# A change to a kernel

A Trainium2 kernel in raw Bass. Each change is traced through the code before it is run; then its result is given, and at the end why.

## The inputs

From the reference program:

~~~python
kernel_name = 'mk_adaln_ffn_d1_seqx_r8_192d27'
_drawn_inputs = setup_inputs
def setup_inputs(seed: int=0):
    np.random.seed(seed)
    _w = jnp.asarray
    def _rec_inputs():
        import jax
        import jax.numpy as jnp
        _rk = jax.random.key(seed)
        x = -7.109e-05 + 0.9999 * jax.random.normal(jax.random.fold_in(_rk, 1), (32, 32, 256), jnp.float32)
        _lenS = 32 - jax.random.randint(jax.random.fold_in(_rk, 7), (32,), 0, max(1, 32 // 4) + 1, jnp.int32)
        _lenS2 = 32 - jax.random.randint(jax.random.fold_in(_rk, 8), (32,), 0, max(1, 32 // 4) + 1, jnp.int32)
        itok_B_1_198 = jax.random.randint(jax.random.fold_in(_rk, 11), (32,), 1, 199, jnp.int32)
        return (x, itok_B_1_198)
    x, itok_B_1_198 = _rec_inputs()
    def _L0_cond_setup():
        import jax, jax.numpy as jnp
        import numpy as np
        B, C, T = (128, 32, 256)
        S, D = (200, 32)
        key = jax.random.key(seed)
        k1, k2, k3 = jax.random.split(key, 3)
        x = jax.random.normal(k1, (B, C, T), dtype=jnp.float32)
        conditions = jax.random.randint(k2, (B,), 0, S, dtype=jnp.int64)
        weights = jax.random.normal(k3, (S, C, D), dtype=jnp.float32) / jnp.sqrt(jnp.float32(C))
        return {'x': x, 'conditions': conditions, 'weights': weights}
    _L0_cond_all = _L0_cond_setup()
    _L0_cond_in = {k: v for k, v in _L0_cond_all.items() if k in ('weights',)}
    del _L0_cond_all
    def _L0_ffn_setup():
        import jax, jax.numpy as jnp
        import numpy as np
        H = 256
        E = 64
        I = 64
        SI = 64
        TOP_K = 8
        B, T = (2, 64)
        key = jax.random.key(seed)
        ks = jax.random.split(key, 8)
        s = 0.02
        return {'h': jax.random.normal(ks[0], (B, T, H), jnp.float32), 'gate_w': jax.random.normal(ks[1], (E, H), jnp.float32) * s, 'gu_w': jax.random.normal(ks[2], (E, 2 * I, H), jnp.float32) * s, 'dp_w': jax.random.normal(ks[3], (E, H, I), jnp.float32) * s, 'sh_gate_w': jax.random.normal(ks[4], (SI, H), jnp.float32) * s, 'sh_up_w': jax.random.normal(ks[5], (SI, H), jnp.float32) * s, 'sh_down_w': jax.random.normal(ks[6], (H, SI), jnp.float32) * s, 'sh_gate1_w': jax.random.normal(ks[7], (1, H), jnp.float32) * s}
    _L0_ffn_all = _L0_ffn_setup()
    _L0_ffn_in = {k: v for k, v in _L0_ffn_all.items() if k in ('gate_w', 'gu_w', 'dp_w', 'sh_gate_w', 'sh_up_w', 'sh_down_w', 'sh_gate1_w')}
    del _L0_ffn_all
    return {'x': x, 'itok_B_1_198': itok_B_1_198, 'L0_cond_weights': _L0_cond_in['weights'], 'L0_ffn_gate_w': _L0_ffn_in['gate_w'], 'L0_ffn_gu_w': _L0_ffn_in['gu_w'], 'L0_ffn_dp_w': _L0_ffn_in['dp_w'], 'L0_ffn_sh_gate_w': _L0_ffn_in['sh_gate_w'], 'L0_ffn_sh_up_w': _L0_ffn_in['sh_up_w'], 'L0_ffn_sh_down_w': _L0_ffn_in['sh_down_w'], 'L0_ffn_sh_gate1_w': _L0_ffn_in['sh_gate1_w']}
def setup_inputs(seed=0):
    import zlib
    import numpy as np
    out = dict(_drawn_inputs(seed))
    spreads = {}
    factors = {'L0_cond_weights': 8.0,
     'L0_ffn_gate_w': 8.0,
     'L0_ffn_gu_w': 8.0,
     'L0_ffn_dp_w': 8.0,
     'L0_ffn_sh_gate_w': 8.0,
     'L0_ffn_sh_up_w': 8.0,
     'L0_ffn_sh_down_w': 8.0,
     'L0_ffn_sh_gate1_w': 8.0}
    for name, (base, spread) in spreads.items():
        noise = np.random.default_rng([zlib.crc32(name.encode()), seed]).standard_normal(out[name].shape)
        drawn = base * np.exp(spread * noise) if base else spread * noise
        out[name] = jnp.asarray(drawn.astype(out[name].dtype))
    for name, factor in factors.items():
        out[name] = (out[name] * factor).astype(out[name].dtype)
    return out
~~~

## The kernel

This version passes the check below. Lines that stand in the diff are not repeated here, as marked.

~~~python
from contextlib import ExitStack
import concourse.bass as bass
from concourse import mybir
BATCH, CHAN, TIME = 32, 32, 256
STATES, COND = 200, 32
TOKENS = BATCH * COND
HALF = TOKENS // 2
KC = TIME // 128
EXPERTS, INNER, TOP = 64, 64, 8
PAIRS = EXPERTS // 2
# ... lines 11 to 17 stand in the diff
    f32, f32r, i32 = mybir.dt.float32, mybir.dt.float32r, mybir.dt.int32
    ALU = mybir.AluOpType
    ACT = mybir.ActivationFunctionType
    AX = mybir.AxisListType
    routing_dram = nc.dram_tensor("routing_dram", (EXPERTS + 1, TOKENS), f32, kind="Internal").ap()
    ctx = ExitStack()
    with ctx:
        def sb(name, shape, dt=f32):
            return ctx.enter_context(nc.sbuf_tensor(name, shape, dt))
        def ps(name, shape, dt=f32):
            return ctx.enter_context(nc.psum_tensor(name, shape, dt))
        def sem(name):
            return ctx.enter_context(nc.semaphore(name))
        x_sb = sb("x_sb", [128, GROUPS, TIME])
        itok_sb = sb("itok_sb", [128, GROUPS], i32)
        chan_of_row = sb("chan_of_row", [128, 1])
        clamped = sb("clamped", [128, GROUPS])
        table_row = sb("table_row", [128, GROUPS], i32)
        gathered = sb("gathered", [128, GROUPS, COND])
        diag = sb("diag", [128, GROUPS, 128])
        h_hi = sb("h_hi", [128, KC, TOKENS], f32r)
        h_lo = sb("h_lo", [128, KC, TOKENS], f32r)
        rw_raw = sb("rw_raw", [128, KC, LOGITS])
        rw_hi = sb("rw_hi", [128, KC, LOGITS], f32r)
# ... lines 42 to 50 stand in the diff
        gu_raw = sb("gu_raw", [128, 2, KC * 256])
        gu_hi = sb("gu_hi", [128, 2, KC * 256], f32r)
        gu_lo = sb("gu_lo", [128, 2, KC * 256], f32r)
        dp_raw = sb("dp_raw", [128, 2, TIME])
        dp_hi = sb("dp_hi", [128, 2, TIME], f32r)
        dp_lo = sb("dp_lo", [128, 2, TIME], f32r)
        route_bc = sb("route_bc", [128, 2, TOKENS])
        silu_sb = sb("silu_sb", [128, 2, HALF])
        inter = sb("inter", [128, SLOTS, HALF])
        inter_hi = sb("inter_hi", [128, SLOTS, HALF], f32r)
        inter_lo = sb("inter_lo", [128, SLOTS, HALF], f32r)
        xt_sb = sb("xt_sb", [128, KC, TOKENS])
        out_sb = sb("out_sb", [128, KC, TOKENS])
        acc = ps("acc", [128, KC * 2, HALF])
        gate_ps = ps("gate_ps", [128, 2, HALF])
        up_ps = ps("up_ps", [128, 2, HALF])
        itok_in = sem("itok_in")
        x_in = sem("x_in")
        rw_in = sem("rw_in")
        xt_in = sem("xt_in")
# ... lines 71 to 80 stand in the diff
        h_ps_ready = sem("h_ps_ready")
        h_hi_ready = sem("h_hi_ready")
        h_ready = sem("h_ready")
        rw_hi_ready = sem("rw_hi_ready")
        rw_ready = sem("rw_ready")
        logits_ready = sem("logits_ready")
        router_step = sem("router_step")
        shifted_ready = sem("shifted_ready")
        exp_ready = sem("exp_ready")
        route_ready = sem("route_ready")
        route_t_ps_ready = sem("route_t_ps_ready")
        route_t_ready = sem("route_t_ready")
        route_out = sem("route_out")
        gu_hi_ready = sem("gu_hi_ready")
        gu_ready = sem("gu_ready")
        dp_hi_ready = sem("dp_hi_ready")
        dp_ready = sem("dp_ready")
        gate_done = sem("gate_done")
        up_done = sem("up_done")
        silu_done = sem("silu_done")
        gated = sem("gated")
        weighted = sem("weighted")
        inter_hi_ready = sem("inter_hi_ready")
        inter_ready = sem("inter_ready")
        down_done = sem("down_done")
        acc_done = sem("acc_done")
        out_ready = sem("out_ready")
        stored = sem("stored")
# ... lines 109 to 117 stand in the diff
            for p in range(2):
# ... lines 119 to 134 stand in the diff
                    sp.dma_start(gu_raw[:, s, :], gu_w[bass.ds(i * 2 + (s + 2), 1), :, :]
                                 .rearrange("a p n -> (a p) n")).then_inc(gu_in[s], 16)
                    sp.wait_ge(dp_ready, i * 2 + (s + 1))
# ... lines 138 to 144 stand in the diff
            sp.dma_start(dp_raw[:, 0, :], dp_w[PAIRS, :, :]).then_inc(dp_in[0], 16)
            sp.wait_ge(weighted, UNITS - 2)
            sp.dma_start(route_bc[0:64, 0, :], routing_dram[EXPERTS:EXPERTS + 1, :].to_broadcast([64, TOKENS])
                         ).then_inc(route_in[0], 16)
            for n, (half, k) in enumerate([(0, 0), (0, 1), (1, 0), (1, 1)]):
                sp.wait_ge(out_ready, n + 1)
                sp.dma_start(out_t[k * 128:k * 128 + 128, half * HALF:(half + 1) * HALF],
                             out_sb[:, k, half * HALF:(half + 1) * HALF]).then_inc(stored, 16)
            sp.wait_ge(stored, 64)
        @block.gpsimd
        def _(pool):
# ... lines 156 to 183 stand in the diff
                                   route_bc[0:64, 0, half * HALF:(half + 1) * HALF], ALU.mult
# ... lines 185 to 190 stand in the diff
                act.wait_ge(gu_in[s], i * 16 + 16)
                if not first:
                    act.wait_ge(up_done, i * 4 + (2 * s - 2))
                act.activation(gu_hi[:, s, :], gu_raw[:, s, :], ACT.Copy).then_inc(gu_hi_ready, 1)
            def split_dp(i, s, first):
                act.wait_ge(dp_in[s], i * 16 + 16)
                if not first:
                    act.wait_ge(down_done, i * 4 + (2 * s - 2))
                act.activation(dp_hi[:, s, :], dp_raw[:, s, :], ACT.Copy).then_inc(dp_hi_ready, 1)
            def silu(i, j, first):
                act.wait_ge(gate_done, i * 4 + (j + 1))
                if not (first and j < 2):
                    act.wait_ge(gated, i * 4 + (j - 1))
                act.activation(silu_sb[:, j % 2, :], gate_ps[:, j % 2, :], ACT.Silu).then_inc(silu_done, 1)
            def inter_split(i, j, first):
                act.wait_ge(weighted, i * 4 + (j + 1))
                if not first:
# ... lines 208 to 226 stand in the diff
                inter_split(0, j, True)
            split_dp(0, 1, True)
            with act.Fori(1, PAIRS // 2) as i:
                for j in range(SLOTS):
                    silu(i, j, False)
                    if j == 0:
                        inter_split(i - 1, 3, False)
                        split_gu(i, 1, False)
                    if j == 1:
                        inter_split(i, 0, False)
                        split_dp(i, 0, False)
                    if j == 2:
                        inter_split(i, 1, False)
                        split_gu(i + 1, 0, False)
                    if j == 3:
                        inter_split(i, 2, False)
                        split_dp(i, 1, False)
            last = PAIRS // 2
            inter_split(last - 1, 3, False)
            for half in range(2):
                act.wait_ge(gate_done, UNITS + half + 1)
                act.wait_ge(gated, UNITS + half - 1)
                act.activation(silu_sb[0:64, half, :], gate_ps[0:64, half, :], ACT.Silu).then_inc(silu_done, 1)
                if half == 0:
                    split_dp(last, 0, False)
            for half in range(2):
                act.wait_ge(weighted, UNITS + half + 1)
                act.wait_ge(down_done, UNITS + half - 3)
                act.activation(inter_hi[0:64, half, :], inter[0:64, half, :], ACT.Copy).then_inc(inter_hi_ready, 1)
        @block.vector
        def _(dve):
            dve.memset(diag[:, :, :], 0.0).then_inc(diag_zero, 1)
            dve.wait_ge(itok_in, 64)
            dve.tensor_scalar(clamped[:, :], itok_sb[:, :], 0.0, float(STATES - 1), ALU.max, ALU.min
                              ).then_inc(clamp_done, 1)
            dve.wait_ge(clamp_done, 1)
            dve.wait_ge(chan_ready, 4)
            dve.tensor_scalar(table_row[:, :], clamped[:, :], float(CHAN), chan_of_row[:, 0:1], ALU.mult, ALU.add
                              ).then_inc(table_row_ready, 1)
            dve.wait_ge(rw_hi_ready, 1)
# ... lines 267 to 276 stand in the diff
                                  ).then_inc(gu_ready, 1)
            def split_dp(i, s):
                dve.wait_ge(dp_hi_ready, i * 2 + (s + 1))
                dve.tensor_tensor(dp_lo[:, s, :], dp_raw[:, s, :], dp_hi[:, s, :].bitcast(f32), ALU.subtract
                                  ).then_inc(dp_ready, 1)
            def gate(i, j, first):
                dve.wait_ge(silu_done, i * 4 + (j + 1))
                dve.wait_ge(up_done, i * 4 + (j + 1))
                if not first:
                    dve.wait_ge(inter_ready, i * 4 + (j - 3))
                dve.tensor_tensor(inter[:, j, :], silu_sb[:, j % 2, :], up_ps[:, j % 2, :], ALU.mult
                                  ).then_inc(gated, 1)
            def inter_split(i, j):
# ... lines 290 to 355 stand in the diff
                inter_split(0, j)
            split_dp(0, 1)
            with dve.Fori(1, PAIRS // 2) as i:
                for j in range(SLOTS):
                    gate(i, j, False)
                    if j == 0:
                        inter_split(i - 1, 3)
                        split_gu(i, 1)
                    if j == 1:
                        inter_split(i, 0)
                        split_dp(i, 0)
                    if j == 2:
                        inter_split(i, 1)
                        split_gu(i + 1, 0)
                    if j == 3:
                        inter_split(i, 2)
                        split_dp(i, 1)
            last = PAIRS // 2
            inter_split(last - 1, 3)
            for half in range(2):
                dve.wait_ge(silu_done, UNITS + half + 1)
                dve.wait_ge(inter_ready, UNITS + half - 3)
                dve.tensor_tensor(inter[0:64, half, :], silu_sb[0:64, half, :], gate_ps[64:128, half, :], ALU.mult
                                  ).then_inc(gated, 1)
                if half == 0:
                    split_dp(last, 0)
            for half in range(2):
                dve.wait_ge(inter_hi_ready, UNITS + half + 1)
                dve.tensor_tensor(inter_lo[0:64, half, :], inter[0:64, half, :],
                                  inter_hi[0:64, half, :].bitcast(f32), ALU.subtract).then_inc(inter_ready, 1)
            dve.wait_ge(xt_in, 16)
            for n, (half, k) in enumerate([(0, 0), (0, 1), (1, 0), (1, 1)]):
                hs = slice(half * HALF, (half + 1) * HALF)
                dve.wait_ge(acc_done, n + 1)
                dve.tensor_tensor(out_sb[:, k, hs], acc[:, 2 * k + half, :], xt_sb[:, k, hs], ALU.add
                                  ).then_inc(out_ready, 1)
        @block.tensor
        def _(pe):
            def passes(out, w_hi, w_lo, m_hi, m_lo, start, stop):
# ... lines 395 to 411 stand in the diff
                    for k in range(KC):
# ... lines 413 to 431 stand in the diff
                    pe.wait_ge(dp_ready, i * 2 + (s + 1))
                pe.wait_ge(inter_ready, i * 4 + (j + 1))
                for k in range(KC):
                    w = slice(k * 128, k * 128 + 128)
# ... lines 436 to 461 stand in the diff
                pe.wait_ge(gated, UNITS + half - 1)
                for k in range(KC):
                    w = slice(k * 256, k * 256 + 128)
                    n = slice(half * HALF, (half + 1) * HALF)
# ... lines 466 to 473 stand in the diff
                for k in range(KC):
                    w = slice(k * 128, k * 128 + 128)
                    passes(acc[:, 2 * k + half, :], dp_hi[0:64, 0, w], dp_lo[0:64, 0, w],
                           inter_hi[0:64, half, :], inter_lo[0:64, half, :], False, True).then_inc(acc_done, 1)
def kernel(x, itok_B_1_198, L0_cond_weights, L0_ffn_gate_w, L0_ffn_gu_w, L0_ffn_dp_w, L0_ffn_sh_gate_w,
           L0_ffn_sh_up_w, L0_ffn_sh_down_w, L0_ffn_sh_gate1_w):
    import numpy as np
    import concourse.bacc as bacc
    from concourse.bass_utils import run_bass_kernel_spmd
    x, gu, dp = np.asarray(x), np.asarray(L0_ffn_gu_w), np.asarray(L0_ffn_dp_w)
    sh_gate, sh_up, sh_down = map(np.asarray, (L0_ffn_sh_gate_w, L0_ffn_sh_up_w, L0_ffn_sh_down_w))
    f32 = gu.dtype
    gu_all = np.zeros((PAIRS + 1, 128, KC, 2, 128), f32)
    gu_all[:PAIRS] = gu.reshape(PAIRS, 2, 2, INNER, KC, 128).transpose(0, 5, 4, 2, 1, 3).reshape(
        PAIRS, 128, KC, 2, 128)
    gu_all[PAIRS, :, :, 0, :INNER] = sh_gate.reshape(INNER, KC, 128).transpose(2, 1, 0)
    gu_all[PAIRS, :, :, 0, INNER:] = sh_up.reshape(INNER, KC, 128).transpose(2, 1, 0)
    dp_all = np.zeros((PAIRS + 1, 128, TIME), f32)
    dp_all[:PAIRS] = dp.reshape(PAIRS, 2, TIME, INNER).transpose(0, 1, 3, 2).reshape(PAIRS, 128, TIME)
    dp_all[PAIRS, :INNER] = sh_down.T
    router = np.zeros((TIME, LOGITS), f32)
    router[:, :EXPERTS] = np.asarray(L0_ffn_gate_w).T
    router[:, EXPERTS] = np.asarray(L0_ffn_sh_gate1_w)[0]
    arrays = {
        "x": np.ascontiguousarray(x.reshape(BATCH * CHAN, TIME)),
        "x_t": np.ascontiguousarray(x.reshape(TOKENS, TIME).T),
        "itok": np.ascontiguousarray(np.asarray(itok_B_1_198).reshape(GROUPS, 4).T),
        "cond_w": np.ascontiguousarray(np.asarray(L0_cond_weights).reshape(STATES * CHAN, COND)),
        "router_w": router,
        "gu_w": gu_all.reshape(PAIRS + 1, 128, KC * 256),
        "dp_w": dp_all,
    }
    nc = bacc.Bacc("TRN2", target_bir_lowering=False, num_devices=1)
    args = [nc.dram_tensor(f"in_{n}", a.shape, mybir.dt.from_np(a.dtype), kind="ExternalInput").ap()
            for n, a in arrays.items()]
    out = nc.dram_tensor("out_t", (TIME, TOKENS), mybir.dt.from_np(x.dtype), kind="ExternalOutput").ap()
    adaln_moe_kernel(nc, *args, out)
    r = run_bass_kernel_spmd(nc, [{f"in_{n}": a for n, a in arrays.items()}], core_ids=[0])
    return np.ascontiguousarray(r.results[0]["out_t"].T).reshape(x.shape)
~~~

## The check

Each version is built for the chip and then run in the instruction-level simulator with its race detector on. The run must end, and the outputs must be finite and agree with the reference within bounds. A version can fail by a data race, a semaphore race, a deadlock, NaN or inf, wrong values, a read of memory that it has not written, or a refusal by the build. The simulator fills memory that was never written with NaN and refuses most reads of bytes that still belong to an earlier tile. The race detector takes semaphore waits and drains, with what follows from them, as order. Queue order serves between TensorE's matmuls and transposes, except in the row-tile case below; on another engine it does not order a compute instruction's write after an earlier compute instruction's read, whatever the distance. It also counts as data races, when nothing orders them, two engines on one PSUM bank and 32-partition quadrant, reads included; two matmuls from different row tiles of one tiling mode into one bank and quadrant; and two Pool instructions in which different Q7 cores both read or both write the same 16 partitions, the cores being counted from each operand's start partition. A wait on an engine's compute instruction covers its earlier compute instructions. Most reads of SBUF or PSUM bytes last written under another tensor's name are refused, padding included.

## Change 1, to the kernel above

~~~diff
--- before.py
+++ after.py
@@ -11,7 +11,6 @@
 LOGITS = EXPERTS + 2
 BLOCKS = TOKENS // 128
 GROUPS = BATCH * CHAN // 128
-LAG = 3
 SLOTS = 4
 UNITS = 2 * PAIRS
 def adaln_moe_kernel(nc, x, x_t, itok, cond_w, router_w, gu_w, dp_w, out_t):
@@ -42,9 +41,9 @@
         rw_lo = sb("rw_lo", [128, KC, LOGITS], f32r)
         top8 = sb("top8", [128, BLOCKS, TOP])
         shifted = sb("shifted", [128, BLOCKS, 2, EXPERTS])
-        small = sb("small", [128, BLOCKS * TOP + BLOCKS])
-        denom = sb("denom", [128, 2 * BLOCKS])
-        recip = sb("recip", [128, 2 * BLOCKS])
+        small = sb("small", [128, 2, 4 * TOP + 4])
+        denom = sb("denom", [128, 2, 8])
+        recip = sb("recip", [128, 2, 8])
         route = sb("route", [128, BLOCKS, EXPERTS + 1])
         route_t = sb("route_t", [EXPERTS + 1, TOKENS])
         ident = sb("ident", [128, 128])
@@ -71,10 +70,11 @@
         gu_in = [sem(f"gu_in{s}") for s in range(2)]
         dp_in = [sem(f"dp_in{s}") for s in range(2)]
         route_in = [sem(f"route_in{s}") for s in range(2)]
+        route_first_in = [[sem(f"route_first_in{s}{h}") for h in range(2)] for s in range(2)]
         chan_ready = sem("chan_ready")
         clamp_done = sem("clamp_done")
         table_row_ready = sem("table_row_ready")
-        gather_in = sem("gather_in")
+        gather_in = [sem(f"gather_in{h}") for h in range(2)]
         diag_zero = sem("diag_zero")
         diag_ready = sem("diag_ready")
         ident_step = sem("ident_step")
@@ -109,9 +109,8 @@
         block = ctx.enter_context(nc.Block())
         @block.sync
         def _(sp):
-            for j in range(4):
-                sp.dma_start(itok_sb[32 * j:32 * j + 32, :],
-                             itok[j:j + 1, :].to_broadcast([32, GROUPS])
+            for j in range(2):
+                sp.dma_start(itok_sb[32 * j:32 * j + 32, :], itok[j:j + 1, :].to_broadcast([32, GROUPS])
                              ).then_inc(itok_in, 16)
             sp.dma_start(x_sb[:, :, :], x.rearrange("(g p) t -> p g t", p=128)).then_inc(x_in, 16)
             sp.dma_start(rw_raw[:, :, :], router_w.rearrange("(k p) e -> p k e", p=128)).then_inc(rw_in, 16)
@@ -119,16 +118,18 @@
                 sp.dma_start(gu_raw[:, p, :], gu_w[p, :, :]).then_inc(gu_in[p], 16)
                 sp.dma_start(dp_raw[:, p, :], dp_w[p, :, :]).then_inc(dp_in[p], 16)
             sp.dma_start(xt_sb[:, :, :], x_t.rearrange("(k p) n -> p k n", p=128)).then_inc(xt_in, 16)
-            sp.wait_ge(route_t_ready, 2)
-            sp.dma_start(routing_dram, route_t[:, :]).then_inc(route_out, 16)
-            sp.wait_ge(route_out, 16)
-            def load_route(p, s):
+            def load_route(p, s, n, arrived):
                 for e in range(2):
-                    sp.dma_start(route_bc[64 * e:64 * e + 64, s, :],
-                                 routing_dram[bass.ds(p * 2 + e, 1), :].to_broadcast([64, TOKENS])
-                                 ).then_inc(route_in[s], 16)
-            for p in range(2):
-                load_route(p, p)
+                    sp.dma_start(route_bc[64 * e:64 * e + 64, s, n],
+                                 routing_dram[bass.ds(p * 2 + e, 1), n].to_broadcast([64, n.stop - n.start])
+                                 ).then_inc(arrived, 16)
+            for half in range(2):
+                n = slice(half * HALF, (half + 1) * HALF)
+                sp.wait_ge(route_t_ready, half + 1)
+                sp.dma_start(routing_dram[:, n], route_t[:, n]).then_inc(route_out, 16)
+                sp.wait_ge(route_out, 16 * half + 16)
+                for p in range(2):
+                    load_route(p, p, n, route_first_in[p][half])
             with sp.Fori(0, PAIRS // 2 - 1) as i:
                 for s in range(2):
                     sp.wait_ge(gu_ready, i * 2 + (s + 1))
@@ -138,7 +139,7 @@
                     sp.dma_start(dp_raw[:, s, :], dp_w[bass.ds(i * 2 + (s + 2), 1), :, :]
                                  .rearrange("a p n -> (a p) n")).then_inc(dp_in[s], 16)
                     sp.wait_ge(weighted, i * 4 + (2 * s + 2))
-                    load_route(i * 2 + (s + 2), s)
+                    load_route(i * 2 + (s + 2), s, slice(0, TOKENS), route_in[s])
             sp.wait_ge(gu_ready, PAIRS - 1)
             sp.dma_start(gu_raw[:, 0, :], gu_w[PAIRS, :, :]).then_inc(gu_in[0], 16)
             sp.wait_ge(dp_ready, PAIRS - 1)
@@ -156,28 +157,32 @@
             for j in range(4):
                 pool.iota(chan_of_row[32 * j:32 * j + 32, :], pattern=[[0, 1]], base=0, channel_multiplier=1,
                           allow_small_or_imprecise_dtypes=True).then_inc(chan_ready, 1)
+            pool.memset(ident[:, :], 0.0).then_inc(ident_step, 1)
+            pool.wait_ge(ident_step, 1)
+            pool.affine_select(out=ident[:, :], in_=ident[:, :], compare_op=ALU.not_equal, fill=1.0,
+                               base=0, pattern=[[-1, 128]], channel_multiplier=1).then_inc(ident_step, 1)
             pool.wait_ge(table_row_ready, 1)
             for g in range(GROUPS):
                 pool.indirect_dma_start(
                     out=gathered[:, g, :], out_offset=None, in_=cond_w,
                     in_offset=bass.IndirectOffsetOnAxis(ap=table_row[:, g:g + 1], axis=0),
-                    bounds_check=STATES * CHAN - 1, oob_is_err=False).then_inc(gather_in, 16)
-            pool.memset(ident[:, :], 0.0).then_inc(ident_step, 1)
-            pool.wait_ge(ident_step, 1)
-            pool.affine_select(out=ident[:, :], in_=ident[:, :], compare_op=ALU.not_equal, fill=1.0,
-                               base=0, pattern=[[-1, 128]], channel_multiplier=1).then_inc(ident_step, 1)
-            def weight(i, j):
+                    bounds_check=STATES * CHAN - 1, oob_is_err=False).then_inc(gather_in[g // 4], 16)
+            def weight(i, j, first):
                 s, half = j // 2, j % 2
                 pool.wait_ge(gated, i * 4 + (j + 1))
-                if half == 0:
-                    pool.wait_ge(route_in[s], i * 32 + 32)
+                if first:
+                    pool.wait_ge(route_first_in[s][half], 32)
+                elif half == 0:
+                    pool.wait_ge(route_in[s], i * 32)
                 pool.tensor_tensor(inter[:, j, :], inter[:, j, :],
                                    route_bc[:, s, half * HALF:(half + 1) * HALF], ALU.mult
                                    ).then_inc(weighted, 1)
-            with pool.Fori(0, PAIRS // 2) as i:
+            for j in range(SLOTS):
+                weight(0, j, True)
+            with pool.Fori(1, PAIRS // 2) as i:
                 for j in range(SLOTS):
-                    weight(i, j)
-            pool.wait_ge(route_in[0], 16 * PAIRS + 16)
+                    weight(i, j, False)
+            pool.wait_ge(route_in[0], 16 * PAIRS - 16)
             for half in range(2):
                 pool.wait_ge(gated, UNITS + half + 1)
                 pool.tensor_tensor(inter[0:64, half, :], inter[0:64, half, :],
@@ -185,6 +190,9 @@
                                    ).then_inc(weighted, 1)
         @block.scalar
         def _(act):
+            for j in range(2, 4):
+                act.dma_start(itok_sb[32 * j:32 * j + 32, :], itok[j:j + 1, :].to_broadcast([32, GROUPS])
+                              ).then_inc(itok_in, 16)
             act.wait_ge(rw_in, 16)
             act.activation(rw_hi[:, :, :], rw_raw[:, :, :], ACT.Copy).then_inc(rw_hi_ready, 1)
             def split_gu(i, s, first):
@@ -208,19 +216,26 @@
                     act.wait_ge(down_done, i * 4 + (j - 3))
                 act.activation(inter_hi[:, j % SLOTS, :], inter[:, j % SLOTS, :], ACT.Copy
                                ).then_inc(inter_hi_ready, 1)
+            def h_split(half):
+                for k in range(KC):
+                    act.wait_ge(h_ps_ready, 2 * half + k + 1)
+                    act.activation(h_hi[:, k, half * HALF:(half + 1) * HALF], acc[:, 2 * k + half, :], ACT.Copy
+                                   ).then_inc(h_hi_ready, 1)
+            def router_exp(half):
+                act.wait_ge(shifted_ready, half + 1)
+                act.activation(small[:, half, :], small[:, half, :], ACT.Exp).then_inc(exp_ready, 1)
+                act.activation(shifted[:, 4 * half:4 * half + 4, :, :], shifted[:, 4 * half:4 * half + 4, :, :],
+                               ACT.Exp).then_inc(exp_ready, 1)
             split_gu(0, 0, True)
-            for n, (half, k) in enumerate([(0, 0), (0, 1), (1, 0), (1, 1)]):
-                act.wait_ge(h_ps_ready, n + 1)
-                act.activation(h_hi[:, k, half * HALF:(half + 1) * HALF], acc[:, 2 * k + half, :], ACT.Copy
-                               ).then_inc(h_hi_ready, 1)
+            h_split(0)
+            router_exp(0)
+            h_split(1)
+            split_gu(0, 1, True)
             silu(0, 0, True)
-            act.wait_ge(shifted_ready, 2)
-            act.activation(small[:, :], small[:, :], ACT.Exp).then_inc(exp_ready, 1)
-            act.activation(shifted[:, :, :, :], shifted[:, :, :, :], ACT.Exp).then_inc(exp_ready, 1)
-            split_gu(0, 1, True)
+            router_exp(1)
             silu(0, 1, True)
+            silu(0, 2, True)
             split_dp(0, 0, True)
-            silu(0, 2, True)
             silu(0, 3, True)
             split_gu(1, 0, False)
             for j in range(3):
@@ -267,10 +282,17 @@
             dve.tensor_tensor(rw_lo[:, :, :], rw_raw[:, :, :], rw_hi[:, :, :].bitcast(f32), ALU.subtract
                               ).then_inc(rw_ready, 1)
             dve.wait_ge(diag_zero, 1)
-            dve.wait_ge(gather_in, 16 * GROUPS)
-            for j in range(4):
-                r = slice(32 * j, 32 * j + 32)
-                dve.tensor_copy(diag[r, :, 32 * j:32 * j + 32], gathered[r, :, :]).then_inc(diag_ready, 1)
+            def fill_diag(half):
+                dve.wait_ge(gather_in[half], 64)
+                for j in range(4):
+                    r, g = slice(32 * j, 32 * j + 32), slice(4 * half, 4 * half + 4)
+                    dve.tensor_copy(diag[r, g, 32 * j:32 * j + 32], gathered[r, g, :]).then_inc(diag_ready, 1)
+            def h_split(half):
+                hs = slice(half * HALF, (half + 1) * HALF)
+                for k in range(KC):
+                    dve.wait_ge(h_hi_ready, 2 * half + k + 1)
+                    dve.tensor_tensor(h_lo[:, k, hs], acc[:, 2 * k + half, :], h_hi[:, k, hs].bitcast(f32),
+                                      ALU.subtract).then_inc(h_ready, 1)
             def split_gu(i, s):
                 dve.wait_ge(gu_hi_ready, i * 2 + (s + 1))
                 dve.tensor_tensor(gu_lo[:, s, :], gu_raw[:, s, :], gu_hi[:, s, :].bitcast(f32), ALU.subtract
@@ -290,66 +312,66 @@
                 dve.wait_ge(inter_hi_ready, i * 4 + (j + 1))
                 dve.tensor_tensor(inter_lo[:, j, :], inter[:, j, :], inter_hi[:, j, :].bitcast(f32), ALU.subtract
                                   ).then_inc(inter_ready, 1)
-            split_gu(0, 0)
-            for n, (half, k) in enumerate([(0, 0), (0, 1), (1, 0), (1, 1)]):
-                dve.wait_ge(h_hi_ready, n + 1)
-                hs = slice(half * HALF, (half + 1) * HALF)
-                dve.tensor_tensor(h_lo[:, k, hs], acc[:, 2 * k + half, :], h_hi[:, k, hs].bitcast(f32),
-                                  ALU.subtract).then_inc(h_ready, 1)
-            steps = 0
-            bank = [acc[:, half, 0:4 * LOGITS].rearrange("p (b e) -> p b e", b=4) for half in range(2)]
-            for half in range(2):
+            steps = [0]
+            def step(ins):
+                steps[0] += 1
+                ins.then_inc(router_step, 1)
+            def router_shift(half):
+                b4 = slice(4 * half, 4 * half + 4)
+                logits = acc[:, half, 0:4 * LOGITS].rearrange("p (b e) -> p b e", b=4)
                 dve.wait_ge(logits_ready, half + 1)
                 for b in range(4):
-                    steps += 1
-                    dve.max(top8[:, 4 * half + b, :], bank[half][:, b, 0:EXPERTS]).then_inc(router_step, 1)
-            for half in range(2):
-                dve.wait_ge(router_step, 4 * half + 4)
+                    step(dve.max(top8[:, 4 * half + b, :], logits[:, b, 0:EXPERTS]))
+                step(dve.tensor_scalar(small[:, half, 4 * TOP:4 * TOP + 4], logits[:, :, EXPERTS], -1.0, None,
+                                       ALU.mult))
+                dve.wait_ge(router_step, steps[0] - 1)
                 for b in range(4):
-                    steps += 1
-                    dve.match_replace(shifted[:, 4 * half + b, 1, :], top8[:, 4 * half + b, :],
-                                      bank[half][:, b, 0:EXPERTS], -3.0e38).then_inc(router_step, 1)
-            for half in range(2):
+                    step(dve.match_replace(shifted[:, 4 * half + b, 1, :], top8[:, 4 * half + b, :],
+                                           logits[:, b, 0:EXPERTS], -3.0e38))
+                step(dve.tensor_tensor(small[:, half, 0:4 * TOP].rearrange("p (b e) -> p b e", b=4),
+                                       top8[:, b4, :], top8[:, b4, 0:1].to_broadcast([128, 4, TOP]), ALU.subtract))
+                step(dve.tensor_tensor(shifted[:, b4, 0, :], logits[:, :, 0:EXPERTS],
+                                       top8[:, b4, 0:1].to_broadcast([128, 4, EXPERTS]), ALU.subtract))
+                dve.wait_ge(router_step, steps[0])
+                dve.tensor_tensor(shifted[:, b4, 1, :], shifted[:, b4, 1, :],
+                                  top8[:, b4, 0:1].to_broadcast([128, 4, EXPERTS]), ALU.subtract
+                                  ).then_inc(shifted_ready, 1)
+            def router_normalise(half):
                 b4 = slice(4 * half, 4 * half + 4)
-                steps += 1
-                dve.tensor_tensor(shifted[:, b4, 0, :], bank[half][:, :, 0:EXPERTS],
-                                  top8[:, b4, 0:1].to_broadcast([128, 4, EXPERTS]), ALU.subtract
-                                  ).then_inc(router_step, 1)
-                steps += 1
-                dve.tensor_scalar(small[:, BLOCKS * TOP + 4 * half:BLOCKS * TOP + 4 * half + 4],
-                                  bank[half][:, :, EXPERTS], -1.0, None, ALU.mult).then_inc(router_step, 1)
-            steps += 1
-            dve.tensor_tensor(small[:, 0:BLOCKS * TOP].rearrange("p (b e) -> p b e", b=BLOCKS), top8[:, :, :],
-                              top8[:, :, 0:1].to_broadcast([128, BLOCKS, TOP]), ALU.subtract
-                              ).then_inc(router_step, 1)
-            dve.wait_ge(router_step, steps)
-            dve.tensor_tensor(shifted[:, :, 1, :], shifted[:, :, 1, :],
-                              top8[:, :, 0:1].to_broadcast([128, BLOCKS, EXPERTS]), ALU.subtract
-                              ).then_inc(shifted_ready, 2)
-            gate(0, 0, True)
-            dve.wait_ge(exp_ready, 1)
-            dve.tensor_reduce(denom[:, 0:BLOCKS], small[:, 0:BLOCKS * TOP].rearrange("p (b e) -> p b e", b=BLOCKS),
-                              AX.X, ALU.add).then_inc(router_step, 1)
-            dve.tensor_scalar(denom[:, BLOCKS:2 * BLOCKS], small[:, BLOCKS * TOP:BLOCKS * TOP + BLOCKS], 1.0, None,
-                              ALU.add).then_inc(router_step, 1)
-            dve.wait_ge(router_step, steps + 2)
-            dve.reciprocal(recip[:, :], denom[:, :]).then_inc(router_step, 1)
-            dve.wait_ge(exp_ready, 2)
-            dve.tensor_tensor(route[:, :, 0:EXPERTS], shifted[:, :, 0, :], shifted[:, :, 1, :], ALU.subtract
-                              ).then_inc(router_step, 1)
-            dve.wait_ge(router_step, steps + 4)
-            dve.tensor_copy(route[:, :, EXPERTS], recip[:, BLOCKS:2 * BLOCKS]).then_inc(route_ready, 1)
-            dve.tensor_tensor(route[:, :, 0:EXPERTS], route[:, :, 0:EXPERTS],
-                              recip[:, 0:BLOCKS].rearrange("p (b e) -> p b e", e=1)
-                              .to_broadcast([128, BLOCKS, EXPERTS]), ALU.mult).then_inc(route_ready, 1)
-            split_gu(0, 1)
-            gate(0, 1, True)
-            for half in range(2):
+                dve.wait_ge(exp_ready, 2 * half + 1)
+                step(dve.tensor_reduce(denom[:, half, 0:4],
+                                       small[:, half, 0:4 * TOP].rearrange("p (b e) -> p b e", b=4), AX.X, ALU.add))
+                step(dve.tensor_scalar(denom[:, half, 4:8], small[:, half, 4 * TOP:4 * TOP + 4], 1.0, None, ALU.add))
+                dve.wait_ge(router_step, steps[0])
+                step(dve.reciprocal(recip[:, half, :], denom[:, half, :]))
+                dve.wait_ge(exp_ready, 2 * half + 2)
+                step(dve.tensor_tensor(route[:, b4, 0:EXPERTS], shifted[:, b4, 0, :], shifted[:, b4, 1, :],
+                                       ALU.subtract))
+                dve.wait_ge(router_step, steps[0])
+                dve.tensor_copy(route[:, b4, EXPERTS], recip[:, half, 4:8]).then_inc(route_ready, 1)
+                dve.tensor_tensor(route[:, b4, 0:EXPERTS], route[:, b4, 0:EXPERTS],
+                                  recip[:, half, 0:4].rearrange("p (b e) -> p b e", e=1)
+                                  .to_broadcast([128, 4, EXPERTS]), ALU.mult).then_inc(route_ready, 1)
+            def route_t_copy(half):
                 dve.wait_ge(route_t_ps_ready, half + 1)
                 dve.tensor_copy(route_t[:, half * HALF:(half + 1) * HALF], acc[0:EXPERTS + 1, 2 + half, :]
                                 ).then_inc(route_t_ready, 1)
+            split_gu(0, 0)
+            fill_diag(0)
+            h_split(0)
+            fill_diag(1)
+            router_shift(0)
+            h_split(1)
+            router_normalise(0)
+            split_gu(0, 1)
+            gate(0, 0, True)
+            router_shift(1)
+            route_t_copy(0)
+            gate(0, 1, True)
+            router_normalise(1)
+            route_t_copy(1)
+            gate(0, 2, True)
             split_dp(0, 0)
-            gate(0, 2, True)
             gate(0, 3, True)
             split_gu(1, 0)
             for j in range(3):
@@ -395,17 +417,15 @@
                 pe.matmul(out, w_hi, m_hi, start=start, stop=False)
                 pe.matmul(out, w_hi, m_lo, start=False, stop=False)
                 return pe.matmul(out, w_lo, m_hi, start=False, stop=stop)
-            pe.wait_ge(x_in, 16)
-            pe.wait_ge(diag_ready, 4)
-            for half in range(2):
+            def condition(half):
+                pe.wait_ge(diag_ready, 4 * half + 4)
                 for k in range(KC):
                     for g in range(GROUPS // 2):
                         gg = half * (GROUPS // 2) + g
                         mm = pe.matmul(acc[:, 2 * k + half, g * 128:g * 128 + 128],
                                        x_sb[:, gg, k * 128:k * 128 + 128], diag[:, gg, :], start=True, stop=True)
                     mm.then_inc(h_ps_ready, 1)
-            pe.wait_ge(rw_ready, 1)
-            for half in range(2):
+            def logits(half):
                 pe.wait_ge(h_ready, 2 * half + 2)
                 for b in range(4):
                     n = slice((4 * half + b) * 128, (4 * half + b + 1) * 128)
@@ -413,19 +433,27 @@
                         mm = passes(acc[:, half, b * LOGITS:(b + 1) * LOGITS], h_hi[:, k, n], h_lo[:, k, n],
                                     rw_hi[:, k, :], rw_lo[:, k, :], k == 0, k == KC - 1)
                 mm.then_inc(logits_ready, 1)
+            def route_transpose(half):
+                pe.wait_ge(route_ready, 2 * half + 2)
+                for b in range(4):
+                    mm = pe.transpose(acc[0:EXPERTS + 1, 2 + half, b * 128:b * 128 + 128],
+                                      route[:, 4 * half + b, :], ident[:, :])
+                mm.then_inc(route_t_ps_ready, 1)
+            def product(i, j, part, bank, done):
+                s, half = j // 2, j % 2
+                for k in range(KC):
+                    w = slice(k * 256 + part * 128, k * 256 + part * 128 + 128)
+                    n = slice(half * HALF, (half + 1) * HALF)
+                    mm = passes(bank[:, half, :], gu_hi[:, s, w], gu_lo[:, s, w], h_hi[:, k, n], h_lo[:, k, n],
+                                k == 0, k == KC - 1)
+                mm.then_inc(done, 1)
             def gate_up(i, j, first):
-                s, half = j // 2, j % 2
-                if half == 0:
-                    pe.wait_ge(gu_ready, i * 2 + (s + 1))
+                if j % 2 == 0:
+                    pe.wait_ge(gu_ready, i * 2 + (j // 2 + 1))
                 if not (first and j < 2):
                     pe.wait_ge(gated, i * 4 + (j - 1))
-                for part, bank, done in ((0, gate_ps, gate_done), (128, up_ps, up_done)):
-                    for k in range(KC):
-                        w = slice(k * 256 + part, k * 256 + part + 128)
-                        n = slice(half * HALF, (half + 1) * HALF)
-                        mm = passes(bank[:, half, :], gu_hi[:, s, w], gu_lo[:, s, w], h_hi[:, k, n], h_lo[:, k, n],
-                                    k == 0, k == KC - 1)
-                    mm.then_inc(done, 1)
+                product(i, j, 0, gate_ps, gate_done)
+                product(i, j, 1, up_ps, up_done)
             def down(i, j, first):
                 s, half = j // 2, j % 2
                 if half == 0:
@@ -436,26 +464,28 @@
                     mm = passes(acc[:, 2 * k + half, :], dp_hi[:, s, w], dp_lo[:, s, w],
                                 inter_hi[:, j, :], inter_lo[:, j, :], first and s == 0, False)
                 mm.then_inc(down_done, 1)
-            pe.wait_ge(h_ready, 4)
-            for j in range(3):
-                gate_up(0, j, True)
+            pe.wait_ge(x_in, 16)
+            condition(0)
+            pe.wait_ge(rw_ready, 1)
+            logits(0)
+            pe.wait_ge(gu_ready, 1)
+            product(0, 0, 0, gate_ps, gate_done)
+            condition(1)
+            product(0, 0, 1, up_ps, up_done)
+            logits(1)
+            gate_up(0, 1, True)
             pe.wait_ge(ident_step, 2)
-            pe.wait_ge(route_ready, 2)
-            for half in range(2):
-                for b in range(4):
-                    mm = pe.transpose(acc[0:EXPERTS + 1, 2 + half, b * 128:b * 128 + 128],
-                                      route[:, 4 * half + b, :], ident[:, :])
-                mm.then_inc(route_t_ps_ready, 1)
+            route_transpose(0)
+            gate_up(0, 2, True)
+            route_transpose(1)
             gate_up(0, 3, True)
-            down(0, 0, True)
-            first = True
-            for j in (0, 1, 2, 3):
+            for j in range(SLOTS):
                 gate_up(1, j, False)
-                down(0 if j < 3 else 1, (j + 1) % 4, first and j < 3)
+                down(0, j, True)
             with pe.Fori(2, PAIRS // 2) as i:
                 for j in range(SLOTS):
                     gate_up(i, j, False)
-                    down(i - 1 if j < 3 else i, (j + 1) % 4, False)
+                    down(i - 1, j, False)
             last = PAIRS // 2
             pe.wait_ge(gu_ready, PAIRS + 1)
             for half in range(2):
@@ -466,8 +496,9 @@
                     mm = passes(gate_ps[:, half, :], gu_hi[:, 0, w], gu_lo[:, 0, w], h_hi[:, k, n], h_lo[:, k, n],
                                 k == 0, k == KC - 1)
                 mm.then_inc(gate_done, 1)
-                down(last - 1, half + 1, False)
-            down(last - 1, 3, False)
+                down(last - 1, half, False)
+            for j in range(2, SLOTS):
+                down(last - 1, j, False)
             pe.wait_ge(dp_ready, PAIRS + 1)
             for half in range(2):
                 pe.wait_ge(inter_ready, UNITS + half + 1)
~~~

### Trace

1. Hunks in order.
- `LAG` removed; `small` [128,2,36], `denom`/`recip` [128,2,8].
- New `route_first_in[s][h]`, `gather_in[h]`.
- SP: two `itok` loads move to ACT; `routing_dram` store and first `route_bc` loads split per half.
- Pool: `ident` earlier; `weight(0,·)` peeled; `route_in` counts drop by 32.
- ACT, DVE: `h_split` and router split per half and reordered.
- PE: prologue reordered; every `down` now lags a full trip.

Banks: `acc[:, n]` is bank n (512 fp32); `gate_ps`, `up_ps` two banks each. GROUPS = BLOCKS = 8, UNITS = 64.

2. Names and DMA counts. No printed line uses `LAG`; `inter_split` uses `SLOTS`. `itok_in`: four DMAs, wait 64, the full total. `gather_in[g // 4]`: four each, wait 64. `route_out`: wait 16 precedes the second store, then 32. `route_first_in[p][half]`: two DMAs, wait 32. `route_in[s]`: SP trip i adds 32 and feeds Pool trip i+1, which waits 32, ..., 480 at Pool i=15. SP trip i+1 is held by `weighted >= 4(i+1)+2s+2`, after that Pool wait. The shared load makes 496 = `16 * PAIRS - 16`. The Trainium skill (DMA: Bandwidth & Descriptors) warns that only the full count means landed; each wait here is the full count in flight.

3. Engine sequences.
- PE: C0, L0, G00, C1, U00, L1, GU01, T0, GU02, T1, GU03, then (GU1j, D0j).
- ACT: gu00, H0, E0, H1, gu01, S00, E1, S01, S02, dp00, S03, gu10, is00..02, dp01.
- DVE: rw_lo, gu00, F0, h0, F1, RS0, h1, RN0, gu01, g00, RS1, rt0, g01, RN1, rt1, g02, dp00, g03, gu10, is00..02, dp01.

Prologue cycle? F0→C0→H0→h0→L0; F1→C1; RS0→E0; C1→H1→h1→L1; E0→RN0; G00→S00, U00→g00; L1→RS1→E1; RN0→T0→rt0; GU01→S01→g01; GU02 needs `gated` 1; RN1→T1→rt1; S02 needs `gated` 1; GU03 needs `gated` 2. Every producer sits earlier in its own queue than anything that depends back on it, so the prologue runs through.

4. Counter orders. `h_ps_ready`, `h_hi_ready`, `h_ready`: half 0 gives 1,2, half 1 gives 3,4, matching `2*half+k+1`. `diag_ready` 4, 8; `exp_ready` 1..4; `route_ready` 2, 4; `shifted_ready` 1, 2. `gate_done` and `up_done` still rise in (i,j) order. `gu_ready`: gu00, gu01, gu10; GU02 waits 2, GU10 waits 3.

5. Banks 0 and 2 (half 0).
- C0 writes both. ACT reads bank 0 on `h_ps_ready` 1, which is the last k=0 matmul, while PE goes on to bank 2. DVE reads after `h_hi_ready`.
- L0 writes bank 0 after `h_ready` 2, covering both readers.
- RS0 reads bank 0 after `logits_ready` 1; PE next writes gate, up, 1, 3.
- T0 writes bank 2 after `route_ready` 2, later than h0. rt0 reads after `route_t_ps_ready` 1.
- D00 writes 0 and 2 after `inter_ready` 1, a DVE instruction later than RS0 and rt0; a wait covers earlier ones.

6. Banks 1 and 3. C1 is their first access. H1, h1, L1 (`h_ready` 4), RS1 (`logits_ready` 2) chain as above. T1 writes bank 3 after `route_ready` 4, later than h1. D01 is covered by `inter_ready` 1, which follows RS1 and rt1. In `down(0, j, True)`, start holds for s == 0: j=0 opens banks 0,2, j=1 opens 1,3, j=2,3 accumulate. Each of the 64 downs runs once: trip 1 does D0j, trips 2..15 do D1..D14, the tail D15,0..3.

7. Removed `pe.wait_ge(h_ready, 4)`: G00, U00 read half 0 of `h_hi`/`h_lo`, covered by L0's `h_ready` 2; GU01 follows L1's `h_ready` 4. `diag` groups 4..7 written by F1 are disjoint from groups 0..3 read by C0.

8. `router_shift(0)`: steps 1..4 max, 5 the `small[32:36]` write; wait `steps[0]-1` = 4 covers `top8`. Steps 6..9 `match_replace`, 10 `small[0:32]`, 11 `shifted[..,0]`; wait 11, then the in-place subtract signals `shifted_ready`. All 36 `small` columns are written before E0. `router_normalise(0)`: 12, 13, wait 13, reciprocal over 8 written columns (14), route 15, wait 15. Half 1 continues 16..30 on disjoint slices; increments come from one FIFO engine. One PSUM input at most per instruction. `-3e38` through Exp gives 0; the arithmetic is unchanged per block.

9. SP per half: `route_t_ready` 1 covers `route_t[:, 0:512]`; the store writes 65 rows of those columns, `route_out` 16 closes the read-back. Half 1 touches other columns. Runs of 2 KiB, broadcast over 64 partitions. The loop's reload of `route_bc[:, s, :]` waits `weighted >= 2s+2`, after Pool waited both `route_first_in[s][·]`. Closed. The loop's `gu`/`dp` loads start after half 1, which needs only rt1.

10. Does the longer `down` lag deadlock in steady state? PE GU(i,j) needs `gated` 4i+j-1, i.e. g two units back. PE D(i-1,j) needs `inter_ready` 4(i-1)+j+1.
- ACT is(i,0), at j=1, waits `down_done >= 4i-3` = D(i-1,0), issued right after GU(i,0); it needs is(i-1,0), long done.
- ACT is(i-1,3), at j=0, waits 4(i-1) = D(i-2,3), end of trip i-1.
- ACT dp(i,0), at j=1, waits 4i-2 = D(i-1,1), after GU(i,1); GU(i,1) needs g(i-1,3), done. D(i-1,1) needs is(i-1,1), done.
- dp(i,1), at j=3, waits 4i = D(i-1,3), after GU(i,3), which needs g(i,1); D needs is(i-1,3), at trip i j=0. Met.
- gu(i+1,0) waits `up_done` 4i+2; gu(i,1) waits 4i.
With i=1: is(1,0) needs D00, which needs dp00 and is00, both prologue; is00 needs `weighted` 1, from g00 and `route_first_in[0][0]`. GU10 ahead of it needs gu10, placed before is00. D02 needs `dp_ready` 2 from dp01. No cycle appears.

11. Overwrites under the lag. `inter_hi[j]` for (i,j) waits `down_done` = D(i-1,j), its last reader; `inter_lo` follows via `inter_hi_ready`. `dp_hi[0]` waits D(i-1,1), `dp_hi[1]` D(i-1,3), the last readers. The `down` order is unchanged, so these counts keep their meaning.

12. Tail. ACT: is(15,3) waits 60 = D(14,3). Silu half 0, then `split_dp(16,0)` waits 62 = D(15,1), issued after shared half 1, which needs `gated` 64 = g(15,3), done before DVE's tail. D(15,1) needs is(15,1). D(15,3) needs is(15,3). Final copies wait 61, 62, readers of slots 0, 1. Runs to the end.

13. Pool. `ident` follows the four `iota`s on other tensors, same-core partition starts for memset and `affine_select`, joined by `ident_step` 1. The new neighbour pair is the last `iota` (writes `chan_of_row[96:128]`, counted from core 0) and the memset of `ident` (partitions 96.. by cores 6,7). Both write partitions 96–127 with different cores, but of different tensors and bytes; the check names this a data race, which needs the same memory. Previously the indirect DMAs and a `table_row_ready` wait, which follows `chan_ready` 4, ordered the pair; that order is now gone.

14. Weighing. The check's wording counts two Pool instructions in which different cores both write the same 16 partitions, with no byte condition, and it includes read-read pairs, so overlap of bytes may not be needed. Each `iota` j≥1 is counted on cores 0,1 for partitions 32j.., while the unordered memset covers them with cores 2j, 2j+1; no wait lies between. Step 13's closing on disjoint bytes is not printed in the rule, though the Trainium skill (GPSIMD Engine Reference) describes the hazard only for data one instruction wrote and the next reads. On that hazard the pair is harmless. All else closes. A pass is forecast, with the `iota`/memset pair the riskiest access, closed only by the separate tensors `chan_of_row` and `ident`.

Verdict before the run: it passes the check (chance of passing: 66 in 100).

### Result

The version failed with a data race.

~~~text
RaceCondition: Serialization hazard (Pool instruction with Q7 core 0 writing SBUF partitions 32-47 then Pool instruction with Q7 core 2 writing SBUF partitions 32-47): the earlier instruction is Pool instruction #7 and engine Pool is only synchronized with Pool instructions through #4 when the current instruction issues; two Q7 cores both reading, or both writing, the same 16 SBUF partitions at the same time can corrupt data and hang the Pool engine (seen on trn2 hardware). Make the Pool engine wait for the earlier instruction's completion before it issues the current one.
Earlier instruction:
I-168 :  PL Iota out=[dt.float32@chan_of_row_set+32:[[1, 32], [1, 1]]] pattern=[[0, 1]] base=0 channel_multiplier=1  update:S[chan_ready]++1
Current instruction:
I-171 :  PL Memset out=[dt.float32@ident_set:[[128, 128], [1, 128]]] mode=Const constant=0  update:S[ident_step]++1
~~~

## Trying a fix

Steps 13 and 14 found this pair. I-168 is the j=1 `iota` (#7, core 0, partitions 32-47); I-171 is the `ident` memset (core 2 there). Pool is synchronized only through #4. A `chan_ready` wait for 4 before the memset covers j=1, 2 and 3 and keeps `ident` early.

~~~diff
--- before.py
+++ after.py
@@ -158,4 +158,5 @@
                 pool.iota(chan_of_row[32 * j:32 * j + 32, :], pattern=[[0, 1]], base=0, channel_multiplier=1,
                           allow_small_or_imprecise_dtypes=True).then_inc(chan_ready, 1)
+            pool.wait_ge(chan_ready, 4)
             pool.memset(ident[:, :], 0.0).then_inc(ident_step, 1)
             pool.wait_ge(ident_step, 1)
~~~

The four `iota`s raise `chan_ready` to exactly 4 before the wait, and they depend on no other engine, so it ends and orders all of them before the memset. The later full-width Pool instructions and the 64-partition tail start at partition 0, so their cores agree. No count or buffer changes. The remaining risk is a fault in the reordered prologue or the lagged `down` that this early stop hid; the trace's counts there hold on recounting. Chance of passing: 89 in 100.

The patched version passed the check.

The run confirms that ordering the `iota`s before the `ident` memset removes the reported race and that no second fault was hidden behind it in the simulator; the patched version was not run on a chip. The patch cures the fault. It gives up only the overlap of the memset with the `iota`s. Moving the `ident` lines back behind `pool.wait_ge(table_row_ready, 1)` would also serve, at the price of that part of the change.

## Why change 1 failed

The check's rule decides: two Pool instructions in which different Q7 cores both write the same 16 partitions need an order, whatever the tensors. Before the change, `pool.wait_ge(table_row_ready, 1)` stood ahead of the memset, and its DVE producer follows `dve.wait_ge(chan_ready, 4)`. The Trainium skill (GPSIMD Engine Reference) says that consecutive Pool instructions are no barrier between cores. This pair on hardware: not run.

The trace in hindsight. Steps 13 and 14 found the pair and the lost order, then excused it. Step 13 said "the check names this a data race, which needs the same memory"; step 14 admitted that this condition "is not printed in the rule", yet concluded "On that hazard the pair is harmless" and let the separate tensors close it. The check's printed rule speaks of partitions and cores only, read-read pairs included. The message adds that this hazard, seen on trn2 hardware, can corrupt data and hang the Pool engine, so being free of the write-then-read hazard did not make the pair harmless. Of what step 13 says ordered the pair before, only the `table_row_ready` wait did; the indirect DMAs between the two did not.

Step 13 named the last `iota` as the neighbour; step 14 rightly widened this to every j≥1 and still forecast a pass.

Steps 5 and 6 hold: D01 itself waits `inter_ready` 2, but D00, ahead of it in the PE queue, waits 1, and both counts follow rt1. The patched version keeps everything else, so the other closings stand in the simulator.

To carry over. When a Pool instruction moves above a Pool wait, list the earlier Pool instructions that the wait ordered and, where both read or both write the same 16 partitions, compare the cores, counted from each operand's start partition. On Pool, a write starting at partition 32 and one starting at 0 that also covers those partitions need a wait or an explicit drain between them, even on different tensors.
